# A change to a kernel

A Trainium2 kernel in raw Bass. Each change is traced through the code before it is run; then its result is given, and at the end why.

## The inputs

The reference program's inputs, by name, type and shape:

~~~text
L0_attn_hidden_states: float32 [8, 256, 128]
L0_attn_Wq: float32 [128, 128]
L0_attn_Wk: float32 [128, 128]
L0_attn_Wv: float32 [128, 128]
L0_attn_Wb: float32 [4, 128]
L0_attn_qconv_w: float32 [128, 4]
L0_attn_kconv_w: float32 [128, 4]
L0_attn_vconv_w: float32 [128, 4]
L0_attn_fir_short_w: float32 [4, 32, 3]
L0_attn_fir_long_w: float32 [4, 32, 63]
L0_attn_gate_w1: float32 [256, 160]
L0_attn_gate_b1: float32 [256]
L0_attn_gate_w2: float32 [16, 256]
L0_attn_log_temp: float32 [4]
L0_attn_base_bias: float32 [4, 4]
L0_attn_floor_raw: float32 [4, 4]
L0_attn_onorm_w: float32 [32]
L0_attn_Wo: float32 [128, 128]
L0_ffn_Wg: float32 [128, 8]
L0_ffn_W11: float32 [8, 128, 256]
L0_ffn_W12: float32 [8, 128, 256]
L0_ffn_W2: float32 [8, 256, 128]
~~~

## The kernel

This version passes the check below. Parts that the changes do not touch are left out, as marked.

~~~python
from contextlib import ExitStack
import concourse.bass as bass
from concourse import mybir
F32 = mybir.dt.float32
F32R = mybir.dt.float32r
ALU = mybir.AluOpType
ACT = mybir.ActivationFunctionType
AX = mybir.AxisListType
P = 128
B, L, D = 8, 256, 128
H, DH = 4, 32
C = 32
NPAIR = B // 2
TOK = 2 * L
NT = TOK // P
M = TOK // C
# ... lines 17 to 20 left out
NP = 4
HID = 256
E, FF = 8, 256
FC = FF // P
A1_VEC, A2_VEC, MIX_VEC, A1_POOL, B_VEC = 6, 22, 5, 28, 16
PADS_READY, ALL_CONSTS = 7, 33
def gv(*halves):
# ... lines 28 to 41 stand in the diff
        [("sig", 3), ("value", 3), ("fuse", 3), ("centre", 0), ("square", 0)],
        [("y", 0), ("add", 0), ("centre", 3), ("spread", 0)], [("gate", 4), ("sig", 4), ("value", 4), ("fuse", 4)],
# ... lines 44 to 56 stand in the diff
    START[at:at] = rest[:count]
    del rest[:count]
for items in SCAN[:-1]:
    if rest and not any(what == "g" for what, _ in items):
        items.append(rest.pop(0))
assert not rest
# ... lines 63 to 73 stand in the diff
def build(nc, x, early, taps_row, late, flr, w11, w12, w2, out):
    ctx = ExitStack()
    with ctx:
        def sb(name, *shape):
            return ctx.enter_context(nc.sbuf_tensor(name, [P, *shape], F32))
# ... lines 79 to 102 left out
        w11_sb, w12_sb = sb("w11_sb", E, FF), sb("w12_sb", E, FF)
        w11_lo, w12_lo = sb("w11_lo", E, FF), sb("w12_lo", E, FF)
# ... lines 105 to 112 left out
        before, after = sb("before", E, E), sb("after", E, E)
# ... lines 114 to 118 left out
        qk_hc, qk_sq = sb("qk_hc", 2, M, DH), sb("qk_sq", 2, M, DH)
        ss, rn = sb("ss", 2, M), sb("rn", 2, M)
        beta = sb("beta", M, C)
# ... lines 122 to 128 left out
        t16 = sb("t16", M, C)
        kn, q_t, attn_t = (taps_room[:, TOK * k:TOK * k + TOK].rearrange("p (m c) -> p m c", c=C) for k in range(3))
        vb = sb("vb", M, DH)
# ... lines 132 to 140 left out
        stats, stats_t = sb("stats", M, C), sb("stats_t", M, C)
        hm = sb("hm", 2, TOK)
        lg = sb("lg", M, C)
        lb = sb("lb", M, NP)
# ... lines 145 to 151 stand in the diff
        x2t, x2_hi, x2_lo = sb("x2t", TOK), sb("x2_hi", TOK), sb("x2_lo", TOK)
        rs, rt, ru = sb("rs", NT, E), sb("rt", NT, E), sb("ru", NT, E)
        cmp, cmq = (lg[:, M // 2 * k:M // 2 * k + M // 2, :].rearrange("p m t -> p (m t)").rearrange(
            "p (j e f) -> p j e f", e=E, f=E) for k in range(2))
        sg = toep_room[:, NP * TOK:(NP + 2) * TOK].rearrange("p (k n) -> p k n", k=2)
        raw = v_room[:, 0:E * FF].rearrange("p (e f) -> p e f", e=E)
        fu = v_room[:, 0:4 * TOK].rearrange("p (k f n) -> p k f n", k=2, f=FC)
        ps = [ctx.enter_context(nc.psum_tensor(f"ps{i}", [P, 512], F32)) for i in range(8)]
        GATE, VALUE, YB = (5, 0), (6, 1), 7
# ... lines 161 to 172 left out
        osq_ready om_ready orn_ready mix_vec ot_ready wo_done x1_ready
        b_cen b_sq b_ms b_rs xn2_ready x2t_done x2t_ready x2_split w_split raw_loaded r_done r_in r_ex gate_done val_done sg_ready fu_ready
        y2_done acc_done out_stored v_vec a1_vec a2_vec b_vec a1_pool""".split()
        s = {n: sem(n) for n in names}
# ... lines 177 to 183 stand in the diff
            def link(ins, n=1):
                count[0] += n
                ins.then_inc(s[name], 1)
                eng.wait_ge(s[name], t * total + count[0])
            def end():
# ... lines 189 to 200 stand in the diff
        def mixed(t, b, last):
            return t if not last else None if t is None else b
        PARTS = (slice(0, NT), slice(NT, 2 * B))
        @block.sync
        def _(sp):
            sp.dma_start(x_sb[:, 0:NT, :], x_d[:, 0:NT, :]).then_inc(s["x_first_loaded"], 16)
            sp.dma_start(early_sb[:, :], early).then_inc(s["early_loaded"], 16)
            sp.dma_start(taps_room[:, :], taps_row.partition_broadcast(P)).then_inc(s["early_loaded"], 16)
            sp.dma_start(late_sb[:, :], late).then_inc(s["late_loaded"], 16)
            sp.dma_start(x_sb[:, NT:2 * B, :], x_d[:, NT:2 * B, :]).then_inc(s["x_rest_loaded"], 16)
            sp.wait_ge(s["zeros_ready"], 1)
            sp.dma_start(shear_d.rearrange("s (g c) k -> (s g) (c k)", g=4), toep_room[:, :]).then_inc(s["shear_stored"], 16)
            sp.wait_ge(s["shear_stored"], 16)
            sheared = bass.AP(shear_d.tensor, 0, [[D * LAGS * C + 1, C], [LAGS * C, D], [1, KL]])
            sp.dma_start(sheared, flr.partition_broadcast(C)).then_inc(s["shear_stored"], 16)
            sp.wait_ge(s["zeros_ready"], 2)
            sp.dma_start(t_d.rearrange("m p j -> p m j"), t16[:, :, :]).then_inc(s["t_zeroed"], 16)
            sp.wait_ge(s["shear_stored"], 32)
            for h in range(H):
                sp.dma_start(toep[C * h:C * h + C, :, :], shear_d[:, C * h:C * h + C, :]).then_inc(s["toep_loaded"], 16)
            sp.wait_ge(s["ln_ms"], 2)
            sp.dma_start(w2_sb[:], w2.rearrange("e (c p) d -> p (e c) d", p=P)).then_inc(s["expert_loaded"], 16)
            sp.wait_ge(s["t_zeroed"], 16)
            def first(u):
                sp.wait_ge(s["a_ready"], u + 1)
                sp.dma_start(a_d.rearrange("m p j -> p m j"), a_hc[:, :, :]).then_inc(s["a_stored"], 16)
                sp.wait_ge(s["a_stored"], u * 16 + 16)
                blocks = a_d.rearrange("m (h k i) j -> k (m h) i j", h=H, k=2)
                for k in range(2):
                    sp.dma_start(a_it[64 * k:64 * k + 64, :, :],
                                 blocks[k, :, :, HB * k:HB * k + HB]).then_inc(s["a_items"], 16)
                sp.wait_ge(s["t_items"], u + 1)
                tblocks = t_d.rearrange("m (h k i) j -> k (m h) i j", h=H, k=2)
                for k in range(2):
                    sp.dma_start(tblocks[k, :, :, HB * k:HB * k + HB],
                                 t_it[64 * k:64 * k + 64, :, :]).then_inc(s["t_stored"], 16)
                freed(sp, "y_done", u)
                freed(sp, "t16t_ready", u)
                sp.wait_ge(s["t_stored"], u * 32 + 32)
                sp.dma_start(t16[:, :, :], t_d.rearrange("m p j -> p m j")).then_inc(s["t16_loaded"], 16)
            first(0)
# ... lines 242 to 250 stand in the diff
            def link(ins):
# ... lines 252 to 261 left out
            pool.memset(t16[:], 0.0).then_inc(s["zeros_ready"], 1)
# ... lines 263 to 286 left out
            def norms(u):
# ... lines 288 to 290 left out
            def first(u):
                chain = chained(pool, "a1_pool", u, A1_POOL)
                pool.wait_ge(s["beta_ready"], u + 1)
                pool.tensor_tensor(nbm[:, :, :], beta[:, :, :], neg_low[:, :].unsqueeze(1).to_broadcast([P, M, C]),
                                   ALU.mult).then_inc(s["nbm_ready"], 1)
                pool.wait_ge(s["at_ready"], u + 1)
                freed(pool, "y_done", u)
                pool.tensor_tensor(a_off_t[:, :, :], a_t[:, :, :], off_up[:, :].unsqueeze(1).to_broadcast([P, M, C]),
                                   ALU.mult).then_inc(s["aoff_ready"], 1)
                pool.wait_ge(s["a_items"], u * 32 + 32)
                freed(pool, "t_stored", u * 32)
                chain(pool.tensor_tensor(t_it[:, :, :], a_it[:, :, :], id16[:, :, :], ALU.add))
                for j in range(1, HB - 1):
                    n = HB - 1 - j
                    pj = prod[:, 0:n * j].rearrange("p (i k) -> p i k", k=j)
                    chain(pool.tensor_tensor(pj, a_it[:, j + 1:HB, j:j + 1].to_broadcast([P, n, j]),
                                             t_it[:, j:j + 1, 0:j].to_broadcast([P, n, j]), ALU.mult))
                    ins = pool.tensor_tensor(t_it[:, j + 1:HB, 0:j], t_it[:, j + 1:HB, 0:j], pj, ALU.add)
                    if j < HB - 2:
                        chain(ins)
                    else:
                        ins.then_inc(s["t_items"], 1)
                chain.end()
# ... lines 314 to 320 stand in the diff
                    pool.wait_ge(s["b_ms"], b + 1)
                    pool.tensor_tensor(st2[:, 2, :], st2[:, 1, :], mh[:, 0:NT], ALU.pow).then_inc(s["b_rs"], 1)
                if u is not None:
                    norms(u)
                    first(u)
                if u is None and t is not None:
# ... lines 327 to 341 stand in the diff
                for h in range(H):
# ... lines 343 to 345 left out
            def chunks(ms, bank, n, lhs, rhs):
                for m in ms:
                    ins = heads(bank(m), n * m % 512, n, lambda q: lhs(q, m), lambda q: rhs(q, m),
                                start=True, stop=True)
# ... lines 350 to 363 stand in the diff
                for j in range(NT):
                    ins = pe.transpose(ps[i][:, P * j:P * j + P], xn[:, NT * i + j, :], ident[:, :])
# ... lines 366 to 373 left out
            def conv(u, part):
# ... lines 375 to 380 stand in the diff
                                    start=(k == 0), stop=(k == 3))
# ... lines 382 to 386 left out
            def project_beta(u):
                pe.wait_ge(s["w_scaled"], 9)
                pe.wait_ge(s["k_silu"], u + 1)
                pe.matmul(ps[1][:, :], wbe[:, :, :], xnp[:, bass.ds(u * 2, 2), KS:KS + L],
                          start=True, stop=True).then_inc(s["beta_done"], 1)
            def scores(u1, half):
                if half == 0:
                    held()
                    pe.wait_ge(s["kq_ready"], u1)
                    pe.wait_ge(s["q_silu"], u1)
                    pe.wait_ge(s["b_tanh"], u1)
# ... lines 398 to 421 left out
            pe.wait_ge(s["v_ready"], NPAIR)
            pe.wait_ge(s["toep_loaded"], 64)
# ... lines 424 to 427 left out
            def expert_product(bank, high, low, i):
                cols = (slice(None), i // FC, slice(P * (i % FC), P * (i % FC) + P))
# ... lines 430 to 471 stand in the diff
                def fir(c):
                    if b is None:
                        long_filter(c)
                def hidden_x(_):
# ... lines 476 to 480 left out
                def hidden_s(_):
# ... lines 482 to 487 left out
                def logits(_):
                    if t is not None:
# ... lines 490 to 492 left out
                                            start=(k == 0), stop=(k == 1))
# ... lines 494 to 499 stand in the diff
                                            start=True, stop=True)
# ... lines 501 to 507 left out
                def t16_off(_):
                    if t is not None:
                        held()
                        freed(pe, "ex_in", t)
                        pe.wait_ge(s["aoff_ready"], t1)
                        pe.wait_ge(s["t16_loaded"], t_16)
                        chunks(range(M), lambda m: ps[4], 32, lambda q, m: a_off_t[q, m, :],
                               lambda q, m: t16[q, m, :]).then_inc(s["y_done"], 1)
                def t32(_):
                    if t is not None:
                        held()
                        pe.wait_ge(s["y_ready"], t1)
                        pe.wait_ge(s["t16t_ready"], t1)
                        chunks(range(M), lambda m: ps[2], 32, lambda q, m: y_sb[q, m, :],
                               lambda q, m: t16_t[q, m, :]).then_inc(s["t32_done"], 1)
                def w(_):
                    if t is not None:
                        held()
                        pe.wait_ge(s["t32_ready"], t1)
                        pe.wait_ge(s["kb_ready"], t1)
                        chunks(range(M), lambda m: ps[3], 32, lambda q, m: kb[q, m, :],
                               lambda q, m: t32_t[q, m, :]).then_inc(s["w_done"], 1)
# ... lines 530 to 535 stand in the diff
                def router(_):
# ... lines 537 to 556 stand in the diff
                        if n == 0:
                            pe.wait_ge(s["w_ready"], t1)
                            pe.wait_ge(s["vb_ready"], t1)
                            pe.wait_ge(s["moved"], t1)
                        else:
                            pe.wait_ge(s_ready[n - 1], t1)
# ... lines 563 to 571 left out
                    if t is not None:
                        held()
                        pe.wait_ge(u_ready[n], t1)
# ... lines 575 to 586 left out
                                        start=(n == 0), stop=True)
# ... lines 588 to 594 stand in the diff
            def turn(i):
# ... lines 596 to 599 left out
            for g in range(2):
                act.wait_ge(s["ln_cen"], g + 1)
                act.activation(xsq[:, PARTS[g], :], xn[:, PARTS[g], :], ACT.Square).then_inc(s["ln_sq"], 1)
                if g == 0:
                    turn(0)
            def project_v(i):
# ... lines 606 to 609 left out
                act.activation(vf[i % 2][:, :, 2:2 + L], ps[4 + i][:, :].rearrange(half, b=2),
                               ACT.Silu).then_inc(s["v_silu"], 1)
# ... lines 612 to 615 left out
            def k_silu(u):
                act.wait_ge(s["k_done"], u + 1)
                act.activation(kf[:, :, :], ps[1][:, :].rearrange(bank, m=M), ACT.Silu).then_inc(s["k_silu"], 1)
            def q_silu(u):
# ... lines 620 to 648 left out
                               ps[FIR[c]][:, :].rearrange("p (c m) -> p c m", c=8), ACT.Copy).then_inc(s["long_ready"], 1)
# ... lines 650 to 663 stand in the diff
                        act.dma_start(raw, w12.rearrange("e d f -> d e f")).then_inc(s["raw_loaded"], 16)
# ... lines 665 to 672 left out
                def square(p):
                    if t is not None:
                        act.wait_ge(s["cen_ready"], t * NP + PATHS.index(p) + 1)
# ... lines 676 to 682 left out
                def exp_in(_):
# ... lines 684 to 686 left out
                def mix_sq(last):
                    pair = mixed(t, b, last)
# ... lines 689 to 691 left out
                def moved(_):
# ... lines 693 to 699 left out
                def tanh(_):
                    if u is not None:
                        project_beta(u)
                def y_out(_):
# ... lines 704 to 706 left out
                def w_out(_):
# ... lines 708 to 711 left out
                def ln_sq(_):
# ... lines 713 to 715 left out
                def x2t_out(_):
                    if b is not None:
                        act.wait_ge(s["x2t_done"], b + 1)
                        act.activation(x2t[:, :], ps[YB][:, :], ACT.Copy).then_inc(s["x2t_ready"], 1)
                def router(_):
                    if b is not None:
                        act.wait_ge(s["r_in"], b + 1)
                        act.activation(rt[:, :, :], rs[:, :, :], ACT.Exp).then_inc(s["r_ex"], 1)
# ... lines 724 to 742 stand in the diff
                        if n:
# ... lines 744 to 747 left out
                    if t is not None and n < NC - 1:
# ... lines 749 to 751 left out
                        act.activation(s_sb[:, :, :], ps[3][:, 0:2 * DH].rearrange("p (b d) -> p b d", b=2),
# ... lines 753 to 760 stand in the diff
            def flat(a):
# ... lines 762 to 766 left out
            def centre(g):
                part = PARTS[g]
                xt = x_sb[:, part, :]
                dve.wait_ge(s[("x_first_loaded", "x_rest_loaded")[g]], 16)
                norm(dve.tensor_reduce(st[:, 0, part], xt, AX.X, ALU.add))
                dve.scalar_tensor_tensor(xn[:, part, :], st[:, 0, part].unsqueeze(2).to_broadcast([P, part.stop - part.start, D]),
                                         -1.0 / D, xt, ALU.mult, ALU.add).then_inc(s["ln_cen"], 1)
            def variance(g):
                v = st[:, 1, PARTS[g]]
                dve.wait_ge(s["ln_sq"], g + 1)
                norm(dve.tensor_reduce(v, xsq[:, PARTS[g], :], AX.X, ALU.add))
                dve.tensor_scalar(v, v, 1.0 / D, 1e-5, ALU.mult, ALU.add).then_inc(s["ln_ms"], 1)
# ... lines 779 to 806 left out
            def k_hc(u):
                dve.wait_ge(s["k_silu"], u + 1)
                dve.transpose(flat(qk_hc[:, 1, :, :]), flat(kf[:, :, :])).then_inc(s["qk_ready"], 1)
            def q_hc(u):
                dve.wait_ge(s["q_silu"], u + 1)
                dve.transpose(flat(qk_hc[:, 0, :, :]), flat(qf[:, :, :])).then_inc(s["qk_ready"], 1)
            def norms(u, chain):
# ... lines 814 to 859 left out
            first = chained(dve, "a1_vec", 0, A1_VEC)
# ... lines 861 to 875 left out
            step = chained(dve, "stats_zero", 0, 7)
# ... lines 877 to 880 left out
            step(dve.tensor_scalar(floor_hc, floor_hc, 0.05, None, ALU.mult))
            step(dve.tensor_copy(w2e[:, :, :, 0:NP], w2r.rearrange("p (k h j) -> p k h j", k=2, h=H)))
            step(dve.tensor_tensor(wo_sb, wo_sb, on_sb.to_broadcast([P, D]), ALU.mult))
            step.end()
# ... lines 885 to 891 stand in the diff
                    chain = chained(dve, "a2_vec", t, A2_VEC)
# ... lines 893 to 896 left out
                def weigh(_):
# ... lines 898 to 904 left out
                    for j in range(NT):
                        of = rt[:, j:j + 1, :].to_broadcast([P, E, E])
# ... lines 907 to 921 left out
                    chain_b(dve.tensor_reduce(st2[:, 3, :], rs[:, :, :], AX.X, ALU.add))
                    chain_b(dve.tensor_scalar(st2[:, 3, :], st2[:, 3, :], 1e-8, None, ALU.add))
                    chain_b(dve.reciprocal(st2[:, 3, :], st2[:, 3, :]))
# ... lines 925 to 948 stand in the diff
                    if u is not None:
                        normalise(u, first)
# ... lines 951 to 961 left out
                def centre(p):
                    if t is None:
                        return
                    if p in (1, 3):
                        dve.wait_ge(s["long_ready"], 4 if p == 1 else 3)
                    if p == 2:
                        dve.wait_ge(s["delta_ready"], t + 1)
                    mean = pmean[:, p, :].rearrange("p (b n) -> p b n", b=2)
                    chain(dve.tensor_reduce(mean, path(p, t), AX.X, ALU.add))
                    dve.scalar_tensor_tensor(by_batch(pcen[:, p, :, :]), mean.unsqueeze(3).to_broadcast([P, 2, NC, DH]),
                                             -1.0 / DH, path(p, t), ALU.mult, ALU.add).then_inc(s["cen_ready"], 1)
                    dve.tensor_scalar(stats[:, :, 2 * p], pmean[:, p, :], 1.0 / DH, None, ALU.mult)
                def spread(p):
# ... lines 975 to 982 left out
                def exp_in(_):
# ... lines 984 to 992 left out
                def softmax(_):
# ... lines 994 to 1005 left out
                def mix(part):
                    def step(last):
                        pair = mixed(t, b, last)
                        if pair is None:
                            return
                        for p in ((0, 1), (2, 3), ())[part]:
                            weight = pr[:, :, p:p + 1].rearrange("p (b n) i -> p b n i", b=2)
                            ins = dve.tensor_tensor(by_batch(pcen[:, p, :, :]), path(p, pair),
                                                    weight.to_broadcast([P, 2, NC, DH]), ALU.mult)
                        if part < 2:
                            chain_m[last](ins)
                        else:
                            chain_m[last](dve.tensor_tensor(pcen[:, 0:2, :, :], pcen[:, 0:2, :, :], pcen[:, 2:4, :, :],
                                                              ALU.add))
                            dve.tensor_tensor(oh[:, :, :], pcen[:, 0, :, :], pcen[:, 1, :, :],
                                              ALU.add).then_inc(s["mix_ready"], 1)
                    return step
                def mean_square(last):
                    pair = mixed(t, b, last)
                    if pair is not None:
                        dve.wait_ge(s["osq_ready"], pair + 1)
                        chain_m[last](dve.tensor_reduce(gm[:, :], psq[:, 0, :, :], AX.X, ALU.add))
                        dve.tensor_scalar(gm[:, :], gm[:, :], 1.0 / DH, 1e-5, ALU.mult, ALU.add).then_inc(s["om_ready"], 1)
                def scale(last):
                    pair = mixed(t, b, last)
                    if pair is not None:
                        dve.wait_ge(s["orn_ready"], pair + 1)
                        chain_m[last](dve.tensor_tensor(oh[:, :, :], oh[:, :, :],
                                                          g1[:, :].unsqueeze(2).to_broadcast([P, M, DH]), ALU.mult))
                        dve.transpose(o_t[:, :], flat(oh[:, :, :])).then_inc(s["ot_ready"], 1)
                        chain_m[last].end()
# ... lines 1037 to 1044 stand in the diff
                        dve.wait_ge(s["t16_loaded"], t * 16 + 16)
                        dve.transpose(flat(t16_t[:, :, :]), flat(t16[:, :, :])).then_inc(s["t16t_ready"], 1)
# ... lines 1047 to 1052 left out
                def t32_add(_):
# ... lines 1054 to 1060 left out
                def beta_hc(_):
                    if u is not None:
                        to_beta(u, first)
# ... lines 1064 to 1069 stand in the diff
                def ln_var(_):
                    if b is not None:
                        dve.wait_ge(s["b_sq"], b + 1)
                        chain_b(dve.tensor_reduce(st2[:, 1, :], sq2[:, :, :], AX.X, ALU.add))
                        dve.tensor_scalar(st2[:, 1, :], st2[:, 1, :], 1.0 / D, 1e-5, ALU.mult, ALU.add).then_inc(s["b_ms"], 1)
                def ln_out(_):
                    if b is not None:
                        dve.wait_ge(s["b_rs"], b + 1)
                        dve.tensor_tensor(cen2[:, :, :], cen2[:, :, :], st2[:, 2, :].unsqueeze(2).to_broadcast([P, NT, D]),
                                          ALU.mult).then_inc(s["xn2_ready"], 1)
# ... lines 1080 to 1085 stand in the diff
                                          ALU.subtract).then_inc(s["x2_split"], 1)
                def router(_):
                    if b is not None:
# ... lines 1089 to 1091 left out
                        dve.tensor_tensor(rs[:, :, :], ps[YB][:, 0:NT * E].rearrange("p (j e) -> p j e", e=E),
                                          st2[:, 3, :].unsqueeze(2).to_broadcast([P, NT, E]),
                                          ALU.subtract).then_inc(s["r_in"], 1)
# ... lines 1095 to 1102 left out
                steps = {"split": parts_of, "fuse": value, "add": down, "norm": norm, "mask": masked, "weigh": weigh, "centre": centre,
                         "spread": spread, "stats": stats_out, "exp_in": exp_in, "softmax": softmax, "mix0": mix(0),
# ... lines 1105 to 1121 stand in the diff
    import concourse.bacc as bacc
# ... lines 1123 to 1133 left out
                           np.tile(a["onorm_w"], H).reshape(P, 1)], axis=1)
# ... lines 1135 to 1141 stand in the diff
        arrays[f"in_{name}"] = v
        args.append(nc.dram_tensor(f"in_{name}", v.shape, mybir.dt.from_np(v.dtype), kind="ExternalInput").ap())
    args.append(nc.dram_tensor("out_y", _OUT, F32, kind="ExternalOutput").ap())
# ... lines 1145 to 1147 left out
~~~

## The check

Each version is built for the chip and then run in the instruction-level simulator with its race detector on. The run must end, and the outputs must be finite and agree with the reference within bounds. A version can fail by a data race, a semaphore race, a deadlock, NaN or inf, wrong values, a read of memory that it has not written, or a refusal by the build. The simulator fills memory that was never written with NaN and refuses most reads of bytes that still belong to an earlier tile.

## Change 1, to the kernel above

~~~diff
--- before.py
+++ after.py
@@ -28,14 +28,16 @@
     return [(what, i) for i in halves for what in ("gate", "sig", "value", "fuse")]
 def y(e):
     return [("y", e), ("add", e)]
-def centre(p):
-    return [("centre", p), ("square", p)]
-START = [("conv", 0), ("t16t", 0), ("mix0", 1), ("mix1", 1), ("mix2", 1), ("t16", 0), ("conv", 1), ("conv", 2),
-         ("vb", 0), ("y_out", 0), ("k_silu", 0), ("k_hc", 0), ("mix_sq", 1), ("t32", 0), ("conv", 3), ("moved", 0),
-         ("scale0", 1), ("t32_add", 0), ("scale1", 1), ("w", 0), ("w_out", 0), ("out", 1), ("ln_cen", 1),
-         ("ln_sq", 1)]
-SCAN = [[("ln_var", 1)], [("ln_out", 1)], [("x2t", 1)], [("q_silu", 0), ("q_hc", 0), ("qk_sq", 0), ("norms", 0)],
-        [("router", 1), ("beta", 0), ("tanh", 0), ("beta_hc", 0)],
+START = [("conv", 0), ("t16t", 0), ("mix0", 1), ("t16", 0), ("y_out", 0), ("dgate", 12), ("dsig", 12),
+         ("dvalue", 12), ("mix1", 1), ("dfuse", 12), ("dy", 5), ("mix2", 1), ("mix_sq", 1), ("dadd", 5), ("conv", 1),
+         ("k_silu", 0), ("t32", 0), ("scale0", 1), ("vb", 0), ("t32_add", 0), ("moved", 0), ("dgate", 13),
+         ("dsig", 13), ("dvalue", 13), ("dfuse", 13), ("w", 0), ("w_out", 0), ("k_hc", 0), ("conv", 2), ("scale1", 1),
+         ("out", 1), ("dgate", 14), ("dsig", 14), ("dvalue", 14)]
+SCAN = [[("ln_cen", 1), ("ln_sq", 1), ("dy", 6), ("dfuse", 14), ("dgate", 15), ("dsig", 15), ("ln_var", 1),
+         ("dadd", 6), ("conv", 3)],
+        [("dvalue", 15), ("ln_out", 1), ("dfuse", 15)], [("x2t", 1), ("dy", 7), ("dadd", 7)],
+        [("q_silu", 0), ("q_hc", 0), ("qk_sq", 0), ("norms", 0)],
+        [("router", 1), ("beta", 0), ("tanh", 0), ("beta_hc", 0), ("dstore", 0)],
         [("gate", 0), ("sig", 0), ("value", 0), ("fuse", 0)],
         [("gate", 1), ("sig", 1), ("value", 1), ("fuse", 1), ("norm", 0), ("gate", 2)],
         [("sig", 2), ("value", 2), ("gate", 3), ("fuse", 2)], [("g", 0), ("weigh", 0)], [("g", 1), ("mask", 0)],
@@ -44,13 +46,10 @@
         [("gate", 5), ("square", 3), ("sig", 5), ("value", 5), ("spread", 3)], [("fuse", 5)],
         [("gate", 6), ("y", 1), ("add", 1), ("sig", 6), ("value", 6), ("centre", 1), ("square", 1)]]
 TAIL = [("fuse", 6), ("delta", 0), ("gate", 7), ("sig", 7), ("value", 7), ("centre", 2), ("spread", 1), ("fuse", 7),
-        ("y", 2), ("add", 2), ("gate", 8), ("sig", 8), ("value", 8), ("fuse", 8), ("square", 2), ("spread", 2),
-        ("gate", 9), ("sig", 9), ("value", 9), ("fuse", 9), ("stats", 0), ("hidden_x", 0), ("y", 3), ("gate", 10),
-        ("sig", 10), ("add", 3), ("value", 10), ("fuse", 10), ("hidden_s", 0), ("y", 4), ("add", 4), ("gelu", 0),
-        ("gate", 11), ("sig", 11), ("value", 11), ("fuse", 11), ("gate", 12), ("sig", 12), ("value", 12),
-        ("fuse", 12), ("y", 5), ("add", 5), ("logits", 0), ("gate", 13), ("sig", 13), ("value", 13), ("fuse", 13),
-        ("exp_in", 0), ("gate", 14), ("sig", 14), ("value", 14), ("fuse", 14), ("y", 6), ("add", 6), ("exp", 0),
-        ("gate", 15), ("sig", 15), ("value", 15), ("fuse", 15), ("softmax", 0), ("y", 7), ("add", 7)]
+        ("square", 2), ("y", 2), ("add", 2), ("hidden_x", 0), ("spread", 2), ("stats", 0), ("gate", 8), ("sig", 8),
+        ("value", 8), ("fuse", 8), ("hidden_s", 0), ("gate", 9), ("sig", 9), ("value", 9), ("fuse", 9), ("gelu", 0),
+        ("y", 3), ("add", 3), ("logits", 0), ("gate", 10), ("sig", 10), ("value", 10), ("exp_in", 0), ("fuse", 10),
+        ("y", 4), ("exp", 0), ("add", 4), ("gate", 11), ("sig", 11), ("value", 11), ("softmax", 0), ("fuse", 11)]
 rest = [("fir", channel) for channel in range(DH // 2, DH)]
 for what, count in (("t16", 2), ("t32", 2), ("w", 2)):
     at = START.index((what, 0)) + 1
@@ -63,11 +62,12 @@
 SCAN[6].append(("split", 0))
 SCAN[9].append(("reload", 0))
 SCAN[12].append(("split", 1))
-after = TAIL.index(("softmax", 0)) + 1
-LAST_TAIL = TAIL[:after] + [("mix0", 0), ("mix1", 0), ("mix2", 0), ("mix_sq", 0), ("scale0", 0)]
-LAST_TAIL += TAIL[after:] + [("scale1", 0)]
-ALONE = [item for item in [("out", 1), ("ln_cen", 1), ("ln_sq", 1), ("ln_var", 1), ("ln_out", 1), ("x2t", 1),
-                           ("router", 1)] if item not in START] + [("weigh", 0), *gv(0, 1, 2, 3)]
+LAST_TAIL = TAIL + [("mix0", 0), ("gate", 12), ("sig", 12), ("value", 12), ("mix1", 0), ("fuse", 12), ("y", 5),
+                    ("mix2", 0), ("mix_sq", 0), ("add", 5), ("gate", 13), ("sig", 13), ("value", 13), ("scale0", 0),
+                    ("fuse", 13), ("scale1", 0)]
+ALONE = [("out", 1), ("dgate", 14), ("dsig", 14), ("dvalue", 14), ("ln_cen", 1), ("ln_sq", 1), ("dy", 6),
+         ("dfuse", 14), ("dgate", 15), ("dsig", 15), ("dvalue", 15), ("ln_var", 1), ("dadd", 6), ("dfuse", 15),
+         ("ln_out", 1), ("x2t", 1), ("dy", 7), ("dadd", 7), ("dstore", 0), ("router", 1), ("weigh", 0), *gv(0, 1, 2, 3)]
 for expert in range(E):
     ALONE += [*y(expert), *gv(*(i for i in (2 * expert + 4, 2 * expert + 5) if i < E * FC))]
 PATHS = (0, 3, 1, 2)
@@ -145,7 +145,7 @@
         g0, gm, g1, pr = sb("g0", M), sb("gm", M), sb("g1", M), sb("pr", M, NP)
         oh = sb("oh", M, DH)
         o_t = sb("o_t", TOK)
-        x1 = sb("x1", NT, D)
+        x1_two = [sb(f"x1_{k}", NT, D) for k in range(2)]
         cen2 = sb("cen2", NT, D)
         sq2 = psq[:, NP - 1, :, :].rearrange("p m d -> p (m d)").rearrange("p (j d) -> p j d", d=D)
         st2 = sb("st2", 4, NT)
@@ -177,7 +177,7 @@
         u_ready = [sem(f"u_ready{n}") for n in range(NC)]
         s_ready = [sem(f"s_ready{n}") for n in range(NC - 1)]
         def freed(eng, name, value):
-            if not (isinstance(value, int) and value <= 0):
+            if value > 0:
                 eng.wait_ge(s[name], value)
         def chained(eng, name, t, total):
             count = [0]
@@ -189,12 +189,10 @@
                 assert count[0] == total, (name, count[0])
             link.end = end
             return link
-        def pipeline(eng, body):
-            body(1, 0, None)
-            with eng.Fori(1, NPAIR - 1) as t:
-                body(t + 1, t, t - 1)
-            body(None, NPAIR - 1, NPAIR - 2)
-            body(None, None, NPAIR - 1)
+        def pipeline(body):
+            for b in range(-1, NPAIR):
+                of = [pair if 0 <= pair < NPAIR else None for pair in (b + 2, b + 1, b, b - 1)]
+                body(*of)
         block = ctx.enter_context(nc.Block())
         x_d = x.rearrange("b (u p) d -> p (b u) d", p=P)
         out_d = out.rearrange("b (u p) d -> p (b u) d", p=P)
@@ -242,9 +240,8 @@
             sp.wait_ge(s["v_ready"], NPAIR)
             sp.wait_ge(s["short_ready"], NPAIR)
             sp.dma_start(raw, w11.rearrange("e d f -> d e f")).then_inc(s["raw_loaded"], 16)
-            first(1)
-            with sp.Fori(1, NPAIR - 1) as t:
-                first(t + 1)
+            for u in range(1, NPAIR):
+                first(u)
         @block.gpsimd
         def _(pool):
             count = [0]
@@ -314,7 +311,7 @@
             def mix_norm(t):
                 pool.wait_ge(s["om_ready"], t + 1)
                 pool.tensor_tensor(g1[:, :], gm[:, :], mh[:, 0:M], ALU.pow).then_inc(s["orn_ready"], 1)
-            def body(u, t, b):
+            def body(u, t, b, c):
                 if b is not None and t is not None:
                     mix_norm(b)
                 if b is not None:
@@ -327,15 +324,18 @@
                     mix_norm(t)
             norms(0)
             first(0)
-            pipeline(pool, body)
-        def two_banks(u, i):
-            return u is None or i >= 4
-        def bank_of(u, i):
-            return i % 2 if two_banks(u, i) else 0
-        def banks_before(u, i):
-            return max((j for j in range(i) if bank_of(u, j) == bank_of(u, i)), default=None)
-        def out_bank(t, e):
-            return (YB, 2)[e % 2] if t is None else YB
+            pipeline(body)
+        def two_banks(p, i):
+            return p >= 2 or 4 <= i < (12, E * FC)[p]
+        def bank_of(p, i):
+            return i % 2 if two_banks(p, i) else 0
+        def units_before(p, i):
+            same = [p * E * FC + i - j for j in range(1, p * E * FC + i + 1)]
+            same = [g for g in same if bank_of(*divmod(g, E * FC)) == bank_of(p, i)]
+            return same[0] + 1 if same else 0
+        def out_bank(p, e):
+            return (YB, 2)[e % 2] if p == NPAIR - 1 else YB
+        OUT_AFTER, X2T_AFTER = 6, 7
         @block.tensor
         def _(pe):
             def heads(bank, col, n, lhs, rhs, **kw):
@@ -350,14 +350,6 @@
                 return ins
             def held():
                 pe.wait_ge(s["pool_consts"], PADS_READY)
-            def counts(*values):
-                out = []
-                for v in values:
-                    if not isinstance(v, int):
-                        v = pe.snap(v)
-                        pe.wait_ge(s["toep_loaded"], v)
-                    out.append(v)
-                return out
             pe.wait_ge(s["pool_consts"], PADS_READY)
             def turn(i):
                 pe.wait_ge(s["xn_ready"], min(i, 1) + 1)
@@ -375,6 +367,8 @@
                 if part == 0:
                     pe.wait_ge(s["w_scaled"], 8)
                     freed(pe, "attn_ready", u)
+                    if u == NPAIR - 1:
+                        pe.wait_ge(s["fu_ready"], 12)
                 bank, w, done = ((1, wkc, "k_done"), (0, wqc, "q_done"))[part // 2]
                 for k in (part % 2 * 2, part % 2 * 2 + 1):
                     ins = pe.matmul(ps[bank][:, :], w[:, k, :], xnp[:, bass.ds(u * 2, 2), k:k + L],
@@ -430,42 +424,43 @@
                 for k, (a, c) in enumerate(((high, x2_hi), (low, x2_hi), (high, x2_lo))):
                     ins = pe.matmul(bank[:, :], a[cols].bitcast(F32R), c[:, :].bitcast(F32R), start=(k == 0), stop=(k == 2))
                 return ins
-            def body(u, t, b):
-                (u1,) = counts(u + 1) if u is not None else (None,)
-                (t1, t_16) = counts(t + 1, t * 16 + 16) if t is not None else (None, None)
-                def gate(i):
-                    if b is None:
+            def body(u, t, b, c):
+                u1 = None if u is None else u + 1
+                (t1, t_16) = (None, None) if t is None else (t + 1, t * 16 + 16)
+                def gate(i, p=b):
+                    if p is None:
                         return
-                    last = banks_before(u, i)
                     if i == 0:
                         pe.wait_ge(s["w_split"], 4)
-                        pe.wait_ge(s["x2_split"], b * 2 + 2)
-                    elif two_banks(u, i) and not two_banks(u, i - 1):
+                        pe.wait_ge(s["x2_split"], p * 2 + 2)
+                    elif u is not None and two_banks(p, i) and not two_banks(p, i - 1):
                         pe.wait_ge(s["attn_ready"], u + 1)
-                    if last is not None:
-                        pe.wait_ge(s["sg_ready"], b * E * FC + last + 1)
-                    expert_product(ps[GATE[bank_of(u, i)]], w11_sb, w11_lo, i).then_inc(s["gate_done"], 1)
-                def value(i):
-                    if b is None:
+                    freed(pe, "sg_ready", units_before(p, i))
+                    expert_product(ps[GATE[bank_of(p, i)]], w11_sb, w11_lo, i).then_inc(s["gate_done"], 1)
+                def value(i, p=b):
+                    if p is None:
                         return
-                    last = banks_before(u, i)
-                    if last is not None:
-                        pe.wait_ge(s["fu_ready"], b * E * FC + last + 1)
-                    expert_product(ps[VALUE[bank_of(u, i)]], w12_sb, w12_lo, i).then_inc(s["val_done"], 1)
-                def down(e):
-                    if b is None:
+                    freed(pe, "fu_ready", units_before(p, i))
+                    expert_product(ps[VALUE[bank_of(p, i)]], w12_sb, w12_lo, i).then_inc(s["val_done"], 1)
+                def down(e, p=b):
+                    if p is None:
                         return
-                    pe.wait_ge(s["fu_ready"], b * E * FC + FC * e + FC)
-                    yb = ps[out_bank(t, e)]
+                    pe.wait_ge(s["fu_ready"], p * E * FC + FC * e + FC)
+                    yb = ps[out_bank(p, e)]
                     if e == 0:
-                        pe.wait_ge(s["r_in"], b + 1)
-                    elif t is not None or e >= 2:
-                        pe.wait_ge(s["acc_done"], b * E + e - (t is None))
+                        pe.wait_ge(s["r_in"], p + 1)
+                    if e == OUT_AFTER and p < NPAIR - 1:
+                        pe.wait_ge(s["x1_ready"], p + 2)
+                    if e == X2T_AFTER and p < NPAIR - 1:
+                        pe.wait_ge(s["x2t_ready"], p + 2)
+                    freed(pe, "acc_done", p * E + e - (p == NPAIR - 1 and e > 0))
                     for j in range(NT):
                         for f in range(FC):
                             ins = pe.matmul(yb[:, P * j:P * j + P], fu[:, e % 2, f, P * j:P * j + P],
                                             w2_sb[:, FC * e + f, :], start=(f == 0), stop=(f == FC - 1))
                     ins.then_inc(s["y2_done"], 1)
+                def later(step):
+                    return lambda i: step(i, c)
                 def g_half(half):
                     if u is not None:
                         scores(u1, half)
@@ -494,6 +489,8 @@
                         ins.then_inc(s["lg_done"], 1)
                 def output(_):
                     if b is not None:
+                        if c is not None:
+                            pe.wait_ge(s["acc_done"], c * E + OUT_AFTER)
                         pe.wait_ge(s["ot_ready"], b + 1)
                         for j in range(NT):
                             ins = pe.matmul(ps[YB][:, P * j:P * j + P], o_t[:, P * j:P * j + P], wo_sb,
@@ -530,6 +527,8 @@
                 def x2t_turn(_):
                     if b is not None:
                         pe.wait_ge(s["xn2_ready"], b + 1)
+                        if c is not None:
+                            pe.wait_ge(s["acc_done"], c * E + X2T_AFTER)
                         for j in range(NT):
                             ins = pe.transpose(ps[YB][:, P * j:P * j + P], cen2[:, j, :], ident[:, :])
                         ins.then_inc(s["x2t_done"], 1)
@@ -537,20 +536,22 @@
                     if b is not None:
                         pe.wait_ge(s["expert_loaded"], 16)
                         pe.wait_ge(s["x2t_ready"], b + 1)
+                        freed(pe, "acc_done", b * E)
                         for j in range(NT):
                             ins = pe.matmul(ps[YB][:, E * j:E * j + E], x2t[:, P * j:P * j + P], wg_sb,
                                             start=True, stop=True)
                         ins.then_inc(s["r_done"], 1)
                 steps = {"gate": gate, "value": value, "y": down, "g": g_half, "fir": fir, "hidden_x": hidden_x,
                          "hidden_s": hidden_s, "logits": logits, "out": output, "conv": project_qk, "beta": beta_out,
-                         "t16": t16_off, "t32": t32, "w": w, "x2t": x2t_turn, "router": router}
+                         "t16": t16_off, "t32": t32, "w": w, "x2t": x2t_turn, "router": router,
+                         "dgate": later(gate), "dvalue": later(value), "dy": later(down)}
                 def run(items):
                     for what, i in items:
                         if what in steps:
                             steps[what](i)
-                run(START)
                 if t is None:
                     return run(ALONE)
+                run(START)
                 for n in range(NC):
                     if t is not None:
                         held()
@@ -588,7 +589,7 @@
                         ins.then_inc(s["o_done"], 1)
                     run(SCAN[2 * n + 1])
                 run(TAIL if u is not None else LAST_TAIL)
-            pipeline(pe, body)
+            pipeline(body)
         @block.scalar
         def _(act):
             half = "p (b l) -> p b l"
@@ -650,14 +651,13 @@
             for c in range(2):
                 long_out(c)
             project(1)
-            def body(u, t, b):
-                def gate(i):
-                    if b is None:
+            def body(u, t, b, c):
+                def gate(i, p=b):
+                    if p is None:
                         return
-                    act.wait_ge(s["gate_done"], b * E * FC + i + 1)
-                    if i >= 2:
-                        act.wait_ge(s["fu_ready"], b * E * FC + i - 1)
-                    act.activation(sg[:, i % 2, :], ps[GATE[bank_of(u, i)]][:, :], ACT.Silu).then_inc(s["sg_ready"], 1)
+                    act.wait_ge(s["gate_done"], p * E * FC + i + 1)
+                    freed(act, "fu_ready", p * E * FC + i - 1)
+                    act.activation(sg[:, i % 2, :], ps[GATE[bank_of(p, i)]][:, :], ACT.Silu).then_inc(s["sg_ready"], 1)
                 def reload(_):
                     if b is None:
                         act.wait_ge(s["w_split"], 2)
@@ -724,19 +724,20 @@
                 steps = {"reload": reload, "sig": gate, "fir": fir, "delta": delta, "square": square, "gelu": hidden, "exp": exp_in,
                          "mix_sq": mix_sq, "moved": moved, "k_silu": beside(k_silu), "q_silu": beside(q_silu),
                          "qk_sq": beside(qk_squares), "tanh": tanh, "y_out": y_out, "w_out": w_out, "ln_sq": ln_sq,
-                         "x2t": x2t_out, "router": router}
+                         "x2t": x2t_out, "router": router, "dsig": lambda i: gate(i, c),
+                         "dstore": lambda _: store(c)}
                 def run(items):
                     for what, i in items:
                         if what in steps:
                             steps[what](i)
-                def store():
-                    if b is not None:
-                        act.wait_ge(s["acc_done"], b * E + E)
-                        act.dma_start(out_d[:, bass.ds(b * NT, NT), :], x1[:, :, :]).then_inc(s["out_stored"], 16)
-                run(START)
+                def store(p):
+                    if p is not None:
+                        act.wait_ge(s["acc_done"], p * E + E)
+                        act.dma_start(out_d[:, bass.ds(p * NT, NT), :], x1_two[p % 2][:, :, :]).then_inc(s["out_stored"], 16)
                 if t is None:
                     run(ALONE)
-                    return store()
+                    return store(b)
+                run(START)
                 for n in range(NC):
                     if t is not None:
                         act.wait_ge(s["u_done"], t * NC + n + 1)
@@ -753,8 +754,7 @@
                                        ACT.Copy).then_inc(s_ready[n], 1)
                     run(SCAN[2 * n + 1])
                 run(TAIL if u is not None else LAST_TAIL)
-                store()
-            pipeline(act, body)
+            pipeline(body)
             act.wait_ge(s["out_stored"], 16 * NPAIR)
         @block.vector
         def _(dve):
@@ -885,7 +885,7 @@
             dve.wait_ge(s["long_ready"], 2)
             ahead = chained(dve, "a1_vec", 1, A1_VEC)
             to_hc(1, ahead)
-            def body(u, t, b):
+            def body(u, t, b, c):
                 if u is not None:
                     first = ahead if b is None else chained(dve, "a1_vec", u, A1_VEC)
                 if t is not None:
@@ -925,24 +925,23 @@
                     chain_b(dve.tensor_tensor(rs[:, :, :], rs[:, :, :], st2[:, 3, :].unsqueeze(2).to_broadcast([P, NT, E]),
                                               ALU.mult))
                     chain_b.end()
-                def value(i):
-                    if b is None:
+                def value(i, p=b):
+                    if p is None:
                         return
                     e, f = i // FC, i % FC
-                    dve.wait_ge(s["sg_ready"], b * E * FC + i + 1)
-                    dve.wait_ge(s["val_done"], b * E * FC + i + 1)
-                    if e >= 2:
-                        dve.wait_ge(s["y2_done"], b * E + e - 1)
-                    dve.tensor_tensor(fu[:, e % 2, f, :], sg[:, i % 2, :], ps[VALUE[bank_of(u, i)]][:, :],
+                    dve.wait_ge(s["sg_ready"], p * E * FC + i + 1)
+                    dve.wait_ge(s["val_done"], p * E * FC + i + 1)
+                    freed(dve, "y2_done", p * E + e - 1)
+                    dve.tensor_tensor(fu[:, e % 2, f, :], sg[:, i % 2, :], ps[VALUE[bank_of(p, i)]][:, :],
                                       ALU.mult).then_inc(s["fu_ready"], 1)
-                def down(e):
-                    if b is None:
+                def down(e, p=b):
+                    if p is None:
                         return
-                    dve.wait_ge(s["y2_done"], b * E + e + 1)
-                    if e >= 1:
-                        dve.wait_ge(s["acc_done"], b * E + e)
+                    x1 = x1_two[p % 2]
+                    dve.wait_ge(s["y2_done"], p * E + e + 1)
+                    freed(dve, "acc_done", p * E + e)
                     for j in range(NT):
-                        ins = dve.scalar_tensor_tensor(x1[:, j, :], ps[out_bank(t, e)][:, P * j:P * j + P], rs[:, j, e:e + 1],
+                        ins = dve.scalar_tensor_tensor(x1[:, j, :], ps[out_bank(p, e)][:, P * j:P * j + P], rs[:, j, e:e + 1],
                                                        x1[:, j, :], ALU.mult, ALU.add)
                     ins.then_inc(s["acc_done"], 1)
                 def norm(_):
@@ -1037,8 +1036,8 @@
                 def output(_):
                     if b is not None:
                         dve.wait_ge(s["wo_done"], b + 1)
-                        freed(dve, "out_stored", b * 16)
-                        dve.tensor_tensor(x1[:, :, :], ps[YB][:, :].rearrange("p (j d) -> p j d", j=NT),
+                        freed(dve, "out_stored", b * 16 - 16)
+                        dve.tensor_tensor(x1_two[b % 2][:, :, :], ps[YB][:, :].rearrange("p (j d) -> p j d", j=NT),
                                           x_sb[:, bass.ds(b * NT, NT), :], ALU.add).then_inc(s["x1_ready"], 1)
                 def t16t(_):
                     if t is not None:
@@ -1064,6 +1063,7 @@
                 def ln_cen(_):
                     if b is not None:
                         dve.wait_ge(s["x1_ready"], b + 1)
+                        x1 = x1_two[b % 2]
                         chain_b(dve.tensor_reduce(st2[:, 0, :], x1[:, :, :], AX.X, ALU.add))
                         dve.scalar_tensor_tensor(cen2[:, :, :], st2[:, 0, :].unsqueeze(2).to_broadcast([P, NT, D]), -1.0 / D,
                                                  x1[:, :, :], ALU.mult, ALU.add).then_inc(s["b_cen"], 1)
@@ -1080,6 +1080,7 @@
                 def x2_parts(_):
                     if b is not None:
                         dve.wait_ge(s["x2t_ready"], b + 1)
+                        freed(dve, "val_done", b * E * FC)
                         dve.tensor_copy(x2_hi[:, :].bitcast(F32R), x2t[:, :]).then_inc(s["x2_split"], 1)
                         dve.wait_ge(s["x2_split"], b * 2 + 1)
                         dve.tensor_tensor(x2_lo[:, :].bitcast(F32R), x2t[:, :], x2_hi[:, :],
@@ -1105,17 +1106,18 @@
                          "mix1": mix(1), "mix2": mix(2), "scale0": mean_square, "scale1": scale, "out": output,
                          "t16t": t16t, "vb": v_beta, "t32_add": t32_add, "k_hc": beside(k_hc), "q_hc": beside(q_hc),
                          "norms": beside(norms, first if u is not None else None), "beta_hc": beta_hc, "ln_cen": ln_cen,
-                         "ln_var": ln_var, "ln_out": ln_out, "x2t": x2_parts, "router": router}
+                         "ln_var": ln_var, "ln_out": ln_out, "x2t": x2_parts, "router": router,
+                         "dfuse": lambda i: value(i, c), "dadd": lambda e: down(e, c)}
                 def run(items):
                     for what, i in items:
                         steps.get(what, lambda _: None)(i)
-                run(START)
                 if t is None:
                     return run(ALONE)
+                run(START)
                 for items in SCAN:
                     run(items)
                 run(TAIL if u is not None else LAST_TAIL)
-            pipeline(dve, body)
+            pipeline(body)
 _OUT = (B, L, D)
 def kernel(**inputs):
     import numpy as np
@@ -1135,7 +1137,7 @@
     taps = np.concatenate([a[n].T.reshape(-1) for n in ("qconv_w", "kconv_w", "vconv_w")])
     laid = [("x", a["hidden_states"]), ("early", early), ("taps", taps), ("late", late),
             ("flr", a["fir_long_w"].reshape(D, KL)[:, ::-1]), ("w11", a["W11"]), ("w12", a["W12"]), ("w2", a["W2"])]
-    nc = bacc.Bacc("TRN2", target_bir_lowering=False, num_devices=1)
+    nc = bacc.Bacc("TRN2", target_bir_lowering=False, num_devices=1, dynamic_dma_scratch_size=2048)
     arrays, args = {}, []
     for name, v in laid:
         v = np.ascontiguousarray(v)
~~~

### Trace

1. Diff, in order.
- START, SCAN and TAIL are rescheduled. Expert units 12..15 and down steps 5..7 of a pair move to the next trip as dgate, dsig, dvalue, dfuse, dy, dadd and dstore. LAST_TAIL and ALONE are rewritten.
- `x1` becomes `x1_two` (two SBUF tensors). `freed` takes only ints. `pipeline` is unrolled and passes (u,t,b,c).
- SP's loop is unrolled.
- `two_banks`, `bank_of`, `units_before` and `out_bank` are now keyed by pair: banks 5/0, 6/1, 7/2.
- PE: `counts` is gone, conv gains a `fu_ready` wait, and gate/value/down/out/x2t/router get new waits.
- ACT: gate takes p, and store takes p. DVE: value, down, output, ln_cen and x2_parts change.
- The DMA scratch becomes 2048 bytes.

2. Trips. b runs -1..3, giving (1,0,N,N), (2,1,0,N), (3,2,1,0), (N,3,2,1), (N,N,3,2). Pairs 0 and 1 run units 0..11 and y 0..4 in TAIL, then 12..15 and 5..7 deferred. Pair 2 runs 12, 13 and y5 in LAST_TAIL, and 14, 15, y6, y7 in ALONE. Pair 3 runs entirely in ALONE. Each unit occurs once and in ascending order, so the cumulative targets p*16+i+1 and p*8+e+1 match.

3. List code. `rest` has 16 channels; 6 go into START and 10 into SCAN. SCAN still opens with five lists before the unchanged ones, so there are as many slots and `assert not rest` is unaffected. `("t16",0)`, `("t32",0)` and `("w",0)` are still in START. `store` is defined after the dict, but its lambda runs later.

4. Can conv of u=3 overwrite banks 0/1 while pair 0 is still read? Pair 0 uses them for odd i in 5..11. `if u == NPAIR - 1: pe.wait_ge(s["fu_ready"], 12)` covers the DVE read of value 11, and DVE had waited for sg 12, so ACT's read of bank 0 is covered too. Deferred units 12..15 of pair 0 have `two_banks(0,12)` false, so they use 5/6 while conv runs. For u=2 no expert has used those banks.

5. Return to two banks. Pair 1, i=4 waits `attn_ready` 4, after conv, beta and scores of u=3. Then i=5 takes bank 0 with units_before = 12. Pair 1's 12..15 use both banks in the trip with u None, where no conv or scores run. units_before(1,12)=27, (1,13)=28, (2,0)=31, (2,1)=32: each is the last user plus one. Single-bank cases: (0,12)=11, (0,13)=13, (1,0)=16. All correct.

6. Bank 7, trip b=1, c=0. dy5 waits acc 5. out waits `acc_done` 6. dy6 waits `x1_ready` 2 and acc 6. x2t waits acc 7. dy7 waits `x2t_ready` 2 and acc 7. The router waits acc 8 and y0 waits `r_in` 2. Every writer follows the preceding reader. In ALONE with c=2 the numbers are 22, `x1_ready` 4, 23, 24. Pair 3: e=1 takes bank 2 with acc 24, e=2 waits acc 25, e=3 waits 26. Correct.

7. fu and sg slots. `freed(dve, "y2_done", p * E + e - 1)`: p=1, e=0 waits 7 (e=6 of pair 0, same slot); e=1 waits 8. ACT's p*16+i-1 at p=1, i=0 is 15, when unit 14 has been consumed. The slots hold across the pair boundary.

8. x1. Output(1) writes x1_two[1] while pair 0 still adds into x1_two[0]. Output(2) waits `out_stored` 16 before reusing slot 0. Could store(1) contribute to that 16? Store(1) waits `acc_done` 16, which DVE raises only at dadd7, after output(2) on the same queue. So only store(0) can satisfy it, and the Trainium skill's shared-semaphore warning on DMA completion is not met. Output(3) and 32 are alike; the last two stores are covered by the wait for all 64.

9. Single buffers that outlive a trip. rs of pair c is last read by dadd7; the router overwrite comes after PE's acc 8 wait and `r_done` (DVE's own wait lies in omitted lines, but the next DVE product needs that matmul). x2_hi/x2_lo are guarded by `val_done` b*16, and gates precede values on PE; the skill states that matmuls complete in program order. PE reads x2t only in the router, long before ACT's next write.

10. Deadlock in START, b=1. PE: t16, dgate12, dvalue12, dy5 (fu 12), conv1, t32. DVE: mix0, mix1, dfuse12 (y2 5, from TAIL), mix2, dadd5 (y2 6), scale0. ACT: y_out, dsig12, mix_sq, k_silu. dy5 needs only fuse 11. t32 needs y_out and t16t. scale0 needs mix_sq, which needs mix2. Then t32_add, dsig13, dfuse13, w, scale1 (Pool `orn_ready`, fed by scale0), out. No cycle.

11. SCAN[0..2]. dy6 needs fu 14 and DVE's output, both in START. dgate15 needs sg 15 from dsig14. dfuse14 needs y2 6. dfuse15 needs dvalue15, which needs fu 15. ln_out needs Pool, fed by ln_var. x2t needs acc 7 from dadd6; dy7 needs ACT's x2t and fu 16; DVE's x2_parts needs val 16, already issued. dstore needs dadd7, and lies at SCAN[4]. ALONE keeps this order.

12. TAIL. hidden_x now precedes the waits of gates 8 and 9. Does its bank rely on those? In the first trip b is None and no gate waits exist, so the passing code's guards there are other waits, likely in the hidden steps themselves. LAST_TAIL: mix0..mix2 after softmax, then mix_sq, scale0, Pool's mix_norm(3), scale1; it closes.

13. Space and chains. x1 grows by 2048 bytes per partition while the scratch shrinks to 2048; the printed DMAs come from SP and ACT, which need no software descriptor ring. MIX_VEC 5 is still mix0, mix1, mix2, scale0, scale1. B and A2 chains keep the same steps, each once per pair.

14. Forecast. Aliases of v_room and toep_room in omitted lines cannot be checked against the longer life of fu and sg. The riskiest printed access is conv of u=3 into banks 0/1, closed by the `fu_ready` 12 wait. No fault is found, so a pass is expected.

Verdict before the run: it passes the check (chance of passing: 82 in 100).

### Result

The version passed the check. It also gave the right result on a Trainium2 chip.

## Why change 1 passed

A near version deadlocked:

~~~text
DeadlockException: Deadlock detected!
simulate(): machine quiescent with 9 timeline(s) still parked — deadlock:
  Core 0: DVE waits for PE, PE waits for DVE.
  Core 0: DVE is stuck at I-5416 (TensorTensor, kernel.py:1035): wo_done (Sem182) is 1 and must be >= 2. PE I-2643 (Matmult, kernel.py:493) would add 1, but comes 4 instructions after I-2639, where PE is stuck; 2 more instructions would add to it.
  Core 0: PE is stuck at I-2639 (EventSemaphore, just before kernel.py:493): acc_done (Sem202) is 6 and must be >= 7. DVE I-5422 (TensorScalarPtr, kernel.py:939) would add 1, but comes 5 instructions after I-5416, where DVE is stuck; 25 more instructions would add to it.
[cut]
~~~

From that version to this one (the hunks that bear on the fault; 2 others are left out):

~~~diff
--- before.py
+++ after.py
@@ -32,8 +32,9 @@
          ("dvalue", 12), ("mix1", 1), ("dfuse", 12), ("dy", 5), ("mix2", 1), ("mix_sq", 1), ("dadd", 5), ("conv", 1),
          ("k_silu", 0), ("t32", 0), ("scale0", 1), ("vb", 0), ("t32_add", 0), ("moved", 0), ("dgate", 13),
-         ("dsig", 13), ("dvalue", 13), ("dfuse", 13), ("w", 0), ("w_out", 0), ("k_hc", 0), ("dy", 6), ("scale1", 1),
-         ("out", 1), ("dadd", 6), ("conv", 2), ("dgate", 14), ("dsig", 14), ("dvalue", 14)]
-SCAN = [[("ln_cen", 1), ("ln_sq", 1), ("dfuse", 14), ("dgate", 15), ("dsig", 15), ("ln_var", 1), ("conv", 3)],
-        [("dvalue", 15), ("ln_out", 1), ("dfuse", 15)], [("dy", 7), ("x2t", 1), ("dadd", 7)],
+         ("dsig", 13), ("dvalue", 13), ("dfuse", 13), ("w", 0), ("w_out", 0), ("k_hc", 0), ("conv", 2), ("scale1", 1),
+         ("out", 1), ("dgate", 14), ("dsig", 14), ("dvalue", 14)]
+SCAN = [[("ln_cen", 1), ("ln_sq", 1), ("dy", 6), ("dfuse", 14), ("dgate", 15), ("dsig", 15), ("ln_var", 1),
+         ("dadd", 6), ("conv", 3)],
+        [("dvalue", 15), ("ln_out", 1), ("dfuse", 15)], [("x2t", 1), ("dy", 7), ("dadd", 7)],
         [("q_silu", 0), ("q_hc", 0), ("qk_sq", 0), ("norms", 0)],
         [("router", 1), ("beta", 0), ("tanh", 0), ("beta_hc", 0), ("dstore", 0)],
@@ -64,8 +65,8 @@
 LAST_TAIL = TAIL + [("mix0", 0), ("gate", 12), ("sig", 12), ("value", 12), ("mix1", 0), ("fuse", 12), ("y", 5),
                     ("mix2", 0), ("mix_sq", 0), ("add", 5), ("gate", 13), ("sig", 13), ("value", 13), ("scale0", 0),
-                    ("fuse", 13), ("y", 6), ("scale1", 0)]
-ALONE = [("out", 1), ("dadd", 6), ("dgate", 14), ("dsig", 14), ("dvalue", 14), ("ln_cen", 1), ("ln_sq", 1),
-         ("dfuse", 14), ("dgate", 15), ("dsig", 15), ("dvalue", 15), ("ln_var", 1), ("dfuse", 15), ("dy", 7),
-         ("ln_out", 1), ("dadd", 7), ("x2t", 1), ("dstore", 0), ("router", 1), ("weigh", 0), *gv(0, 1, 2, 3)]
+                    ("fuse", 13), ("scale1", 0)]
+ALONE = [("out", 1), ("dgate", 14), ("dsig", 14), ("dvalue", 14), ("ln_cen", 1), ("ln_sq", 1), ("dy", 6),
+         ("dfuse", 14), ("dgate", 15), ("dsig", 15), ("dvalue", 15), ("ln_var", 1), ("dadd", 6), ("dfuse", 15),
+         ("ln_out", 1), ("x2t", 1), ("dy", 7), ("dadd", 7), ("dstore", 0), ("router", 1), ("weigh", 0), *gv(0, 1, 2, 3)]
 for expert in range(E):
     ALONE += [*y(expert), *gv(*(i for i in (2 * expert + 4, 2 * expert + 5) if i < E * FC))]
@@ -335,5 +336,5 @@
         def out_bank(p, e):
             return (YB, 2)[e % 2] if p == NPAIR - 1 else YB
-        OUT_AFTER = 7
+        OUT_AFTER, X2T_AFTER = 6, 7
         @block.tensor
         def _(pe):
@@ -449,6 +450,8 @@
                     if e == 0:
                         pe.wait_ge(s["r_in"], p + 1)
-                    if e >= OUT_AFTER and p < NPAIR - 1:
+                    if e == OUT_AFTER and p < NPAIR - 1:
                         pe.wait_ge(s["x1_ready"], p + 2)
+                    if e == X2T_AFTER and p < NPAIR - 1:
+                        pe.wait_ge(s["x2t_ready"], p + 2)
                     freed(pe, "acc_done", p * E + e - (p == NPAIR - 1 and e > 0))
                     for j in range(NT):
~~~

The tightest point is bank 7 in the trip with b=1, c=0. PE's `output` waits `acc_done` for `c * E + OUT_AFTER`, while DVE's `output` waits `wo_done` for `b + 1`, which only PE's `output` raises. PE may therefore wait only for additions that DVE runs before its own `("out", 1)`.

Here `OUT_AFTER` is 6, and count 6 comes from `("dadd", 5)`, well before `("out", 1)` in START. `("dy", 6)` and `("dadd", 6)` both follow in SCAN[0], and the `x1_ready` wait at e=6 keeps that product out of the bank until DVE has read it.

The near version put `("dy", 6)` before `("out", 1)`, `("dadd", 6)` after it, and set `OUT_AFTER = 7`. Its message shows exactly that: PE I-2639 wants `acc_done` 7 and has 6; DVE I-5422 would add it, but follows I-5416, which wants `wo_done` 2 from PE I-2643, behind I-2639. Its ALONE list had the same order (not run, since the earlier trip stopped).

The deciding rule comes from the code, confirmed by the message: each engine's list runs in order, and a wait needs its increment ahead of any counter-wait.

The trace in hindsight. The forecast was right. Steps 6 and 10 decided it: `out` waits `acc_done` 6, and dadd5 precedes `out` on DVE, though step 10 never joined the two.

Step 2, "Pairs 0 and 1 run units 0..11 and y 0..4 in TAIL", is false: units 0..5, the gate, sig and value of unit 6, and y 0 and 1 stand in SCAN, and TAIL starts at `("fuse", 6)`. The order and the counts it draws still hold.

Step 10, "dy5 needs only fuse 11", is false: `down` also waits `acc_done` 5, which `("add", 4)` in TAIL supplies.

Step 11, "ALONE keeps this order", is false: ALONE runs `("dfuse", 15)` before `("ln_out", 1)` and `("dstore", 0)` before `("router", 1)`; SCAN has both the other way round.

Steps 9, 12, 13 and 14 leaned on left-out lines for `rs`, the hidden-step guards, part of the chain counts and the room aliases. The pass and the chip result raise no fault there.

To carry over. When deferred work shares a PSUM bank with a later stage, take each new count that PE waits for, find the step that raises it, and check that this step stands before any step of the same engine that waits for PE's product; check it in every list that holds either of the two.
